# Share of batch 0's score-maximum units run inside the projection loop

A Trainium2 kernel in raw Bass, reviewed for correctness before it was run.

## The reference

~~~python
import numpy as np
import jax
import jax.numpy as jnp
def _softmax(x, axis=-1):
    return jax.nn.softmax(x, axis=axis)
def _gelu(x):
    return jax.nn.gelu(x, approximate=True)
def _silu(x):
    return jax.nn.silu(x)
def _sigmoid(x):
    return jax.nn.sigmoid(x)
def _layernorm(x, axis=-1, eps=1e-05):
    m = jnp.mean(x, axis=axis, keepdims=True)
    v = jnp.var(x, axis=axis, keepdims=True)
    return (x - m) / jnp.sqrt(v + eps)
def _scatter_add(tgt, idx, src, axis=0):
    return tgt.at[idx].add(src)
def _segment_sum(src, seg, n):
    return jax.ops.segment_sum(src, seg, n)
kernel_name = 'mk_prb_d1_jaxref_r4_d2ff12'
def setup_inputs(seed: int=0):
    np.random.seed(seed)
    _w = jnp.asarray
    def _L0_attn_setup():
        import jax, jax.numpy as jnp
        import numpy as np
        B, S, E, H = (2, 512, 256, 16)
        D = E // H
        NEG_INF = -1e+30
        def alibi_slopes(n_head):
            return jnp.asarray([2.0 ** (-8.0 * (i + 1) / n_head) for i in range(n_head)], dtype=jnp.float32)
        key = jax.random.key(seed)
        ks = jax.random.split(key, 5)
        scale = 0.02
        return {'x': jax.random.normal(ks[0], (B, S, E), dtype=jnp.float32), 'W_kqv': jax.random.normal(ks[1], (E, 3 * E), dtype=jnp.float32) * scale, 'b_kqv': jnp.zeros((3 * E,), dtype=jnp.float32), 'W_proj': jax.random.normal(ks[2], (E, E), dtype=jnp.float32) * scale, 'b_proj': jnp.zeros((E,), dtype=jnp.float32), 'slopes': alibi_slopes(H)}
    _L0_attn_in = _L0_attn_setup()
    def _L0_ffn_setup():
        import jax, jax.numpy as jnp
        import numpy as np
        key = jax.random.key(seed)
        k0, k1, k2, k3 = jax.random.split(key, 4)
        B, S, D, F, E = (8, 512, 256, 512, 8)
        x = jax.random.normal(k0, (B, S, D), dtype=jnp.float32)
        Wg = jax.random.normal(k1, (D, E), dtype=jnp.float32) * 0.02
        W1 = jax.random.normal(k2, (E, D, F), dtype=jnp.float32) * 0.02
        W2 = jax.random.normal(k3, (E, F, D), dtype=jnp.float32) * 0.02
        return {'x': x, 'Wg': Wg, 'W1': W1, 'W2': W2}
    _L0_ffn_in = _L0_ffn_setup()
    _d = {'L0_attn_x': _L0_attn_in['x'], 'L0_attn_W_kqv': _L0_attn_in['W_kqv'], 'L0_attn_b_kqv': _L0_attn_in['b_kqv'], 'L0_attn_W_proj': _L0_attn_in['W_proj'], 'L0_attn_b_proj': _L0_attn_in['b_proj'], 'L0_attn_slopes': _L0_attn_in['slopes'], 'L0_ffn_Wg': _L0_ffn_in['Wg'], 'L0_ffn_W1': _L0_ffn_in['W1'], 'L0_ffn_W2': _L0_ffn_in['W2']}
    _x0 = _d['L0_attn_x']
    _d['L0_attn_x'] = jax.random.normal(jax.random.fold_in(jax.random.key(seed), 1), (8, 512, 256), dtype=_x0.dtype)
    del _x0
    return _d
def reference(L0_attn_x, L0_attn_W_kqv, L0_attn_b_kqv, L0_attn_W_proj, L0_attn_b_proj, L0_attn_slopes, L0_ffn_Wg, L0_ffn_W1, L0_ffn_W2):
    def _L0_attn_ref(x, W_kqv, b_kqv, W_proj, b_proj, slopes):
        import jax, jax.numpy as jnp
        import numpy as np
        B, S, E, H = (2, 512, 256, 16)
        D = E // H
        NEG_INF = -1e+30
        def alibi_slopes(n_head):
            return jnp.asarray([2.0 ** (-8.0 * (i + 1) / n_head) for i in range(n_head)], dtype=jnp.float32)
        b, s, e = x.shape
        kqv = x @ W_kqv + b_kqv
        k, q, v = jnp.split(kqv, 3, axis=-1)
        k = k.reshape(b, s, H, D)
        q = q.reshape(b, s, H, D)
        v = v.reshape(b, s, H, D)
        attn = jnp.einsum('bqhd,bkhd->bhqk', q, k) * (1.0 / jnp.sqrt(jnp.float32(D)))
        i = jnp.arange(s)[:, None]
        j = jnp.arange(s)[None, :]
        rel = (j - i).astype(jnp.float32)
        bias = slopes[:, None, None] * jnp.tril(rel)
        bias = jnp.where(j > i, NEG_INF, bias)
        attn = jax.nn.softmax(attn + bias[None], axis=-1)
        y = jnp.einsum('bhqk,bkhd->bqhd', attn, v).reshape(b, s, e)
        return y @ W_proj + b_proj
    def _L0_ffn_ref(x, Wg, W1, W2):
        import jax, jax.numpy as jnp
        import numpy as np
        B, S, D = x.shape
        E = Wg.shape[1]
        T = B * S
        cap = max(1, T // E)
        xt = x.reshape(T, D)
        logits = xt @ Wg
        probs = jax.nn.softmax(logits, axis=-1)
        pT = probs.T
        _, top_idx = jax.lax.top_k(pT, cap)
        sel = jnp.zeros((E, T), dtype=bool).at[jnp.arange(E)[:, None], top_idx].set(True)
        masked = jnp.where(sel, pT, -jnp.inf)
        assigned = sel.any(axis=0)
        tok2exp = jnp.where(assigned, jnp.argmax(masked, axis=0), jnp.argmax(pT, axis=0))
        weights = jnp.take_along_axis(probs, tok2exp[:, None], axis=1)[:, 0]
        out = jnp.zeros_like(xt)
        for e in range(E):
            gate = jnp.where(tok2exp == e, weights, 0.0)
            h = jax.nn.gelu(xt @ W1[e], approximate=False) @ W2[e]
            out = out + gate[:, None] * h
        return out.reshape(B, S, D)
    x = L0_attn_x
    xn = _layernorm(x, axis=-1)
    x = x + _L0_attn_ref(xn, L0_attn_W_kqv, L0_attn_b_kqv, L0_attn_W_proj, L0_attn_b_proj, L0_attn_slopes) + _L0_ffn_ref(xn, L0_ffn_Wg, L0_ffn_W1, L0_ffn_W2)
    return x
_drawn_inputs = setup_inputs
def setup_inputs(seed=0):
    import zlib
    import numpy as np
    out = dict(_drawn_inputs(seed))
    spreads = {'L0_attn_b_kqv': (0.0, 0.278), 'L0_attn_b_proj': (0.0, 0.1)}
    factors = {'L0_ffn_Wg': 4.0, 'L0_ffn_W1': 3.803, 'L0_ffn_W2': 3.721, 'L0_attn_slopes': 2.909}
    for name, (base, spread) in spreads.items():
        noise = np.random.default_rng([zlib.crc32(name.encode()), seed]).standard_normal(out[name].shape)
        drawn = base * np.exp(spread * noise) if base else spread * noise
        out[name] = jnp.asarray(drawn.astype(out[name].dtype))
    for name, factor in factors.items():
        out[name] = (out[name] * factor).astype(out[name].dtype)
    return out
~~~

## The kernel before

This version passed the check below.

Parts that the change does not touch are left out, as marked.

~~~python
from contextlib import ExitStack
import concourse.bass as bass
from concourse import mybir
F32, F16, BF16 = mybir.dt.float32, mybir.dt.float16, mybir.dt.bfloat16
I32, U32 = mybir.dt.int32, mybir.dt.uint32
ALU = mybir.AluOpType
ACT = mybir.ActivationFunctionType
AX = mybir.AxisListType.X
P = 128
B, S, E, H, D = 8, 512, 256, 16, 16
T = B * S
NT = T // P
TB = S // P
EC = E // P
X, FF = 8, 512
FC = FF // P
CAP = T // X
SLOTS = 8
AHEAD = 4
OUT_BANKS = (4, 5, 0, 1)
HID_BANKS = (2, 3, 6)
HID = len(HID_BANKS)
ROWS_FIRST = 3
TILES = NT + X
WORK = TILES - 1
HG = 4
NG = H // HG
NP = H // 2
WS = 256.0
WQ = 16.0
SCORE = 1.0 / (4.0 * WQ * WQ)
POS = 32.0
SHIFT = 32768.0
NEG = -1e30 / SCORE
FAR_Q = -60000.0
EPS = 1e-5
HALF = 64
R_DATA = 3
BLOCKS = 3
ROWS = BLOCKS * D
R_SHIFT = R_DATA + ROWS
R_FREE = R_SHIFT + 2
QROWS = ROWS + 2
FARS = HALF - R_FREE
FAR = -(-S // (2 * FARS + 1))
MID = 256
VW = D + 1
ROW = 2 * E + 4
BITS = 30
ROUTED = 4
SCATTERS = ((5, 4), (6, 4))
YN = NG + 1
NO_TOKEN = 1 << 20
UNITS = [((0, 3),), ((1, 3),), ((0, 2), (0, 0)), ((1, 2), (1, 0)), ((0, 1), (1, 1))]
NU = len(UNITS)
EARLY_FROM = 5
EARLY = 4 * (B - EARLY_FROM)
EARLY_AT = lambda n, c: 4 * (n - EARLY_FROM) + c
max_bank = lambda u: 0 if u < EARLY else 2 * (u % 2)
max_free = lambda u: u if u <= EARLY else u - 1
PIECES = [(0, (0,)), (1, (0,)), (0, (1, 3)), (1, (1, 3)), (None, (2,))]
PARTS = [(c, j) for c in range(2) for j in range(len(PIECES))]
NSJ = len(PARTS)
SLOTS_ROW = NSJ * NG
LEAD = 10
STEPS = [(0, u) for u in (1, 8, 15, 22, 29, 36)] + [(n, u) for n in range(1, ROUTED) for u in (2, 8, 14)]
at_slot = lambda n, u: (n + u // SLOTS_ROW, u % SLOTS_ROW // NSJ, u % NSJ)
COUNT_AT = {at_slot(n, u): it for it, (n, u) in enumerate(STEPS)}
TOTAL_AT = {at_slot(n, u + 5): it for it, (n, u) in enumerate(STEPS)}
TAKE_AT = {at_slot(n, u + 6): it for it, (n, u) in enumerate(STEPS)}
assert 2 * len(STEPS) == BITS
UNITS_BY = lambda n, u: min((n * SLOTS_ROW + u + LEAD) // 2, NU * NG * (B - 1))
UNITS_AT = lambda n, u: range(UNITS_BY(n, u) if n + u else 0, UNITS_BY(n, u + 1))
TURN = SLOTS_ROW - LEAD + 1
PROJECT = {(2, 2): (0, (0, 1)), (2, 3): (0, (2, 3)), (2, 5): (1, (0, 1)), (2, 6): (1, (2, 3)),
           (2, 8): (2, (0, 1)), (2, 9): (2, (2, 3)), (3, 3): (3, (0, 1)), (3, 4): (3, (2, 3))}
RESIDUAL = {(2, 4): 0, (2, 7): 1, (3, 0): 2, (3, 5): 3}
W_AT = (0, 512, 1024, 896)
W_ALL = 1280
PIECES_AT = {3: (0,), 6: (1, 2, 3)}
NQ = 4
def layer(nc, x, w_kqv, b_kqv, w_proj, b_proj, slopes, wg, w1, w2, out):
    x_t = x.rearrange("b (t p) e -> b p t e", p=P)
    qk_d = [nc.dram_tensor(f"{n}_parts", [B, 2, r, NP * S], F16, kind="Internal").ap() for n, r in (("k", ROWS), ("q", QROWS))]
    xa_d = nc.dram_tensor("x_plus_attention", [T, E], F32, kind="Internal").ap()
    ws_d = nc.dram_tensor("expert_parts", [X, P, 2, 2, 1024], F16, kind="Internal").ap()
    xs_d = nc.dram_tensor("sorted_rows", [TILES * P, ROW], F16, kind="Internal").ap()
    xs_words = xs_d.bitcast(I32)
    out_rows = out.rearrange("b s e -> (b s) e")
    xa_t = xa_d.rearrange("(b t p) e -> b p t e", p=P, t=TB)
    with ExitStack() as ctx:
        def sb(name, shape, dt):
            return ctx.enter_context(nc.sbuf_tensor(name, shape, dt))
        def sem(name):
            return ctx.enter_context(nc.semaphore(name))
        def sems(name, n=2):
            return [sem(f"{name}{i}") for i in range(n)]
        ps = ctx.enter_context(nc.psum_tensor("ps", [P, 8, 512], F32))
        bank = [ps[:, i, :] for i in range(8)]
        id16 = sb("id16", [P, P], F16)
        idb = sb("idb", [P, P], BF16)
        idf = sb("idf", [P, P], F32)
        ones = sb("ones", [P, P], BF16)
        tri = sb("tri", [P, P], BF16)
        own = sb("own", [P, P], BF16)
        maxmask = sb("maxmask", [P, P], BF16)
        bits = sb("bits", [P, BITS // 2, 3], U32)
        epst = sb("epst", [P, 1], F32)
        seg = sb("seg", [P, X, NT], F32)
        rank8 = sb("rank8", [P, X, NT], F32)
        lim = sb("lim", [P, X, NT], F32)
        sno = sb("sno", [P, TILES, X], F32)
        iot = sb("iot", [P, TILES * X], I32)
        tok = sb("tok", [P, NT], I32)
        w_h = sb("w_h", [P, EC, 3 * E + X], F16)
        w_l = sb("w_l", [P, EC, 3 * E + X], F16)
        bqk = sb("bqk", [P, 4], F32)
        wp = sb("wp", [P, NG, E], F32)
        sl = sb("sl", [P, 7, H], F32)
        slb = sb("slb", [P, 3, H], F16)
        qs = sb("qs", [P, 2, 2, NP, S], F16)
        ks = sb("ks", [P, 2, NP, S], F16)
        pr_all = sb("pr_all", [P, 8, W_ALL], F32)
        vt = sb("vt", [P, B, TB, H, VW], F32)
        xnp = sb("xnp", [P, NT, ROW], F16)
        ysb = sb("ysb", [P, 2, S], F32)
        yt = sb("yt", [P, S // 32, 32], F32)
        rec = sb("rec", [P, S // 32], F32)
        rec_wide = sb("rec_wide", [P, S], F32)
        yn = sb("yn", [P, YN, S], F32)
        xr = sb("xr", [P, TB, E], F32)
        mx = sb("mx", [P, 2, 2, NP, TB], F32)
        cc = sb("cc", [HALF, 2, P], F16)
        w_low = sb("w_low", [P, 2, 512], F16)
        lg = sb("lg", [P, NT, X], F32)
        pe8 = sb("pe8", [P, NT, X], F32)
        pr = sb("pr", [P, X, NT], F32)
        thr8 = sb("thr8", [P, X], F32)
        thr = sb("thr", [P, 1], F32)
        cand = sb("cand", [P, 3], F32)
        cnt1 = sb("cnt1", [P, 3], BF16)
        hit = sb("hit", [P, X, NT], BF16)
        cnt = sb("cnt", [P, X], BF16)
        acc = sb("acc", [P, 3], U32)
        r32 = sb("r32", [P, 6, NT], F32)
        r8 = sb("r8", [P, 6, X], F32)
        rr = [sb(f"rr{i}", [P, X, NT], F32) for i in range(3)]
        gtb = sb("gtb", [P, X, NT], BF16)
        prt = rr[0][:, :, :].rearrange("p e t -> p (e t)")
        third = rr[1][:, :, :].bitcast(BF16)[:, :, 0:NT]
        prt_e = prt.rearrange("p (e t) -> p e t", e=X)
        pos = sb("pos", [P, NT], I32)
        ecmp = sb("ecmp", [P, TILES, X], F32)
        eidf = sb("eidf", [P, TILES], F32)
        place = sb("place", [P, SLOTS], F32)
        codes = sb("codes", [P, TILES // SLOTS], I32)
        bvs = w_low[:, :, :].rearrange("p a b -> p (a b)").bitcast(F32)[:, 0:NG * 32].rearrange("p (g c) -> p g c", g=NG)
        posi = rec_wide[:, :].bitcast(I32)
        c_rows = ysb[:, 0, :].bitcast(F16)[:, 0:S]
        K_POS, K_ONES = slice(0, 3), slice(32, 34)
        K_FAR, Q_FAR = slice(64, 64 + 2 * FARS), slice(96, 96 + 2 * FARS)
        wk_f = yn[:, :, :].rearrange("p a b -> p (a b)")[:, 0:EC * (3 * E + X)].rearrange("p (k c) -> p k c", k=EC)
        flat = pr_all[:, :, :].rearrange("p a b -> p (a b)")
        at = [0]
        def cut(n_bytes, dt, pattern=None, **dims):
            n = n_bytes // 4
            v = flat[:, at[0]:at[0] + n]
            at[0] += n
            assert at[0] <= 8 * W_ALL
            v = v if dt == F32 else v.bitcast(dt)
            return v.rearrange(pattern, **dims) if pattern else v
        xin = [cut(4096, F32, "p (t e) -> p t e", t=TB) for _ in range(3)]
        xn = cut(4096, F32, "p (t e) -> p t e", t=TB)
        xt = [cut(4096, F16, "p (a k n) -> p a k n", a=2, k=EC) for _ in range(2)]
        pt = [[cut(2048, F16, "p (s n) -> p s n", s=2) for _ in range(4)] for _ in range(2)]
        old = [w[:, :, :].rearrange("p k c -> p (k c)") for w in (w_h, w_l)]
        wq = [w[:, 0:1024].bitcast(F32) for w in old]
        wq_part = [(w[:, 1024:1536], w_low[:, j, :]) for j, w in enumerate(old)]
        token = sb("token", [P, 8, 2], I32)
        bst = sb("bst", [P, TB, 6], F32)
        mv = sb("mv", [P, TB, 2], F32)
        std = sb("std", [P, TB], F32)
        rstd = sb("rstd", [P, TB], F32)
        w1_sb = xnp[:, :, :].rearrange("p a b -> p (a b)")[:, 0:X * 2 * 1024] \
            .rearrange("p (x a w) -> p x a w", x=X, a=2)
        w2_h = vt[:, 0:4].rearrange("p b t h w -> p (b t h w)").bitcast(F16)[:, 0:X * 1024] \
            .rearrange("p (x w) -> p x w", x=X)
        w2_l = qs[:, 0].rearrange("p a c n -> p (a c n)").rearrange("p (x w) -> p x w", x=X)
        at[0] = 0
        xT = cut(8 * 4 * P * 2, F16, "p (q a c) -> p q a c", q=8, a=4)
        hg = cut(HID * FF * 4, F32, "p (q c) -> p q c", q=HID)
        hh = cut(HID * 2 * FF * 2, F16, "p (q a c) -> p q a c", q=HID, a=2)
        assert at[0] <= 4 * W_ALL
        at[0] = 4 * W_ALL
        xg = cut(8 * E * 4, F32, "p (q c) -> p q c", q=8)
        ob = cut(8 * E * 4, F32, "p (q c) -> p q c", q=8)
        empty = ecmp[:, :, :].rearrange("p a b -> p (a b)").bitcast(F16)[:, 0:ROW]
        const_made = sem("const_made")
        pool_step = sem("pool_step")
        w_in, sl_in, cst_in = sem("w_in"), sem("sl_in"), sem("cst_in")
        dve_step = sem("dve_step")
        act_step = sem("act_step")
        w_split = sem("w_split")
        x_in, x_free = sems("x_in", 3), sem("x_free")
        stats = sem("stats")
        std_made = sem("std_made")
        xn_made, xw_made = sem("xn_made"), sem("xw_made")
        t_made, t_used = sem("t_made"), sem("t_used")
        qk_made, hi_made, lo_made = sem("qk_made"), sem("hi_made"), sem("lo_made")
        parts_out = [sems(f"parts_out{p}_", 4) for p in range(2)]
        v_made, v_used = sem("v_made"), sem("v_used")
        we_in, we_hi, we_lo, we_out = sems("we_in"), sem("we_hi"), sem("we_lo"), sems("we_out")
        sl_made, al_made, rows_in = sem("sl_made"), sem("al_made"), sems("rows_in", 3)
        lg_made, exp8, pr_made = sem("lg_made"), sem("exp8"), sem("pr_made")
        grp_in = [sems(f"grp_in{p}_", NG) for p in range(2)]
        xr_in, xa_out = sem("xr_in"), sem("xa_out")
        sm_made, max_made = sem("sm_made"), sem("max_made")
        ct_made, c_made, c_in = sem("ct_made"), sem("c_made"), sems("c_in")
        s_made, exp_made, sel_made = sem("s_made"), sem("exp_made"), sem("sel_made")
        y_zero, y_made, y_copied, y_normal = sem("y_zero"), sem("y_made"), sem("y_copied"), sem("y_normal")
        pj_made, xadd_made = sem("pj_made"), sem("xadd_made")
        cnt_made, tot_made = sem("cnt_made"), sem("tot_made")
        rt_dve, rt_pe = sem("rt_dve"), sem("rt_pe")
        pos_made, scattered, list_init, w1_in, w2_in = sem("pos_made"), sem("scattered"), sem("list_init"), sem("w1_in"), sem("w2_in")
        xs_in, xT_in, h_made, hg_made, hh_made, hl_made, o_made, ob_made = (
            sems("xs_in", SLOTS), sems("xT_in", SLOTS), sem("h_made"), sem("hg_made"), sem("hh_made"),
            sem("hl_made"), sem("o_made"), sem("ob_made"))
        xg_in, ob_out = sems("xg_in", SLOTS), sems("ob_out", SLOTS)
        rec_made = sem("rec_made")
        consts = sem("consts")
        apart = sem("apart")
        zrows_in, bvs_zero, bias_made, wp_made = sem("zrows_in"), sem("bvs_zero"), sem("bias_made"), sem("wp_made")
        zeros, marks_read, tot_read = sem("zeros"), sem("marks_read"), sem("tot_read")
        prt_made, thr_made = sem("prt_made"), sem("thr_made")
        block = ctx.enter_context(nc.Block())
        def after(eng, signal, value):
            if not isinstance(value, int) or value > 0:
                eng.wait_ge(signal, value)
        def wait_apart(eng, signal, value):
            eng.wait_ge(signal, value)
            eng.sem_inc(apart, 1)
        def halves(st, rows):
            return [st[HALF * e + rows.start:HALF * e + rows.stop] for e in range(2)]
        @block.sync
        def _(sp):
            sp.dma_start(xin[0], x_t[0]).then_inc(x_in[0], 16)
            sp.dma_start(wk_f[:, :, 0:3 * E], w_kqv.rearrange("(k p) c -> p k c", p=P)).then_inc(w_in, 16)
            sp.dma_start(wk_f[:, :, 3 * E:], wg.rearrange("(k p) c -> p k c", p=P)).then_inc(w_in, 16)
            for c in range(4):
                sp.dma_start(bqk[:, c:c + 1], b_kqv[c * P:(c + 1) * P].rearrange("(h d) -> d h", d=D),
                             allow_slow_non_contiguous=True).then_inc(w_in, 16)
            sp.dma_start(sl[0:3, 0, :], slopes.partition_broadcast(3)).then_inc(sl_in, 16)
            sp.wait_ge(const_made, 11)
            for j in range(HG):
                sp.dma_start(wp[32 * j:32 * j + D, :, :],
                             w_proj.rearrange("(g j d) n -> j d g n", g=NG, d=D)[j]).then_inc(cst_in, 16)
# ... lines 257 to 406 left out
        def _(pool):
# ... lines 408 to 509 left out
            for n in range(B):
# ... lines 511 to 513 left out
                for g in range(NG):
                    G = NG * n + g
# ... lines 516 to 565 left out
        def _(act):
# ... lines 567 to 627 left out
            for n in range(B):
                for g in range(NG):
                    G = NG * n + g
# ... lines 631 to 657 left out
        def _(dve):
# ... lines 659 to 723 left out
            for n in range(B):
# ... lines 725 to 728 left out
                for c in range(4):
                    dve.wait_ge(hi_made, 4 * n + c + 1)
                    dve.scalar_tensor_tensor(out=pt[n % 2][c][:, 1, :], in0=bank[2 + c], scalar=bqk[:, c:c + 1],
                                             in1=pt[n % 2][c][:, 0, :], op0=ALU.add, op1=ALU.subtract).then_inc(lo_made, 1)
                    if n >= EARLY_FROM:
                        row_max(0, EARLY_AT(n, c) // NU, EARLY_AT(n, c) % NU)
                if n < B - 1:
# ... lines 736 to 798 left out
            TT = lambda *a, **k: mark(dve.tensor_tensor(*a, **k))
# ... lines 800 to 916 left out
        def _(pe):
# ... lines 918 to 960 left out
            W = (w_h, w_l)
            for n in range(B):
                pe.wait_ge(t_used, 2 * n + 2)
                xt_n = xt[n % 2]
                for c in range(4):
                    after(pe, lo_made, 4 * (n - 1) + c + 1)
                    six(bank[2 + c], lambda a_, k: W[a_][:, k, c * P:(c + 1) * P],
                        lambda b_, k: xt_n[:, b_, k, :]).then_inc(qk_made, 1)
                    if (n, c) == (EARLY_FROM, 0):
                        rows_ready()
                    if n >= EARLY_FROM:
                        max_unit(0, EARLY_AT(n, c) // NU, EARLY_AT(n, c) % NU)
                for t in range(TB):
                    if n < B - 1 and t == 2:
                        if n >= EARLY_FROM:
                            pe.wait_ge(max_made, EARLY_AT(n + 1, 0))
                        turn_rows(n + 1)
# ... lines 978 to 1053 left out
            for n in range(B):
                for g in range(NG):
                    G = NG * n + g
# ... lines 1057 to 1150 left out
_INS = ['L0_attn_x', 'L0_attn_W_kqv', 'L0_attn_b_kqv', 'L0_attn_W_proj', 'L0_attn_b_proj', 'L0_attn_slopes',
        'L0_ffn_Wg', 'L0_ffn_W1', 'L0_ffn_W2']
def kernel(**inputs):
# ... lines 1154 to 1159 left out
    for name in _INS:
        a = _np.ascontiguousarray(inputs[name])
        arrays[f"in_{name}_dram"] = a
        args.append(nc.dram_tensor(f"in_{name}_dram", a.shape, _mybir.dt.from_np(a.dtype), kind="ExternalInput").ap())
    args.append(nc.dram_tensor("out_0_dram", (B, S, E), _mybir.dt.float32, kind="ExternalOutput").ap())
# ... lines 1165 to 1168 left out
~~~

## The change

The kernel needs row maxima of batch 0's scores before its attention can start. It can compute some of those maximum units between the Q/K projections of the last batches. `EARLY_FROM` names the first batch whose projection loop carries such units, one after each of its four chunks. Setting it to 8 gives `EARLY = 0`, so all twenty units of batch 0 run after the projections, alternating between PSUM banks 0 and 2.

~~~diff
--- before.py
+++ after.py
@@ -52,9 +52,9 @@
 YN = NG + 1
 NO_TOKEN = 1 << 20
 UNITS = [((0, 3),), ((1, 3),), ((0, 2), (0, 0)), ((1, 2), (1, 0)), ((0, 1), (1, 1))]
 NU = len(UNITS)
-EARLY_FROM = 5
+EARLY_FROM = 8
 EARLY = 4 * (B - EARLY_FROM)
 EARLY_AT = lambda n, c: 4 * (n - EARLY_FROM) + c
 max_bank = lambda u: 0 if u < EARLY else 2 * (u % 2)
 max_free = lambda u: u if u <= EARLY else u - 1
~~~

## The check

The check is the build for the chip, then a run in the instruction-level simulator with its race detector on. The run must end, and the outputs must be finite and agree with the reference within bounds. The ways it can end:

A. it passes
B. a data race: two accesses to the same memory (SBUF, PSUM or DRAM) that nothing orders, a PSUM bank conflict among them
C. a semaphore race: a wait that different increments can meet, or an increment or clear that is not ordered with a wait and can change what the wait sees
D. deadlock or hang: instructions wait on each other for ever, whether the build finds the cycle, the simulator stops, or the run times out
E. NaN or inf turns up in an output or on the way
F. wrong values: finite, but they differ from the reference by more than the check allows
G. a read of memory that was never written or still holds another tile's data, or an access out of bounds
H. the build refuses the kernel: no space, an operand or instruction that the hardware rules do not allow, or a check of the builder such as low-precision accumulation
I. the chip stops the program with an error

## The review, before the run

**What the constant changes.** `B` is 8, so `EARLY = 4 * (B - EARLY_FROM)` falls from 12 to 0. Every test `n >= EARLY_FROM` is false for n = 0..7. The negative values that `EARLY_AT` would give are therefore never used.

**Unit counts.** In the projection loop, PE drops 12 `max_unit` calls and DVE drops 12 `row_max` calls, so the two sides stay paired. If the omitted code after the loop starts from `EARLY`, both sides run units 0..19 there. The `sm_made` and `max_made` totals then match, and a hang is unlikely.

**Least trusted: the readiness call.** PE calls `rows_ready()` under `if (n, c) == (EARLY_FROM, 0):`.
- In the old version this fires at (5, 0), just before the first `max_unit` reads `qs` and `ks`.
- In the new version n never reaches 8, so this call is never emitted.
- No other call is visible, and no other visible use of `EARLY_FROM` handles the value `B`.

By its name and position, the function holds PE's waits for the constant score rows: positions, ones, far rows and zero fill. Their semaphores look like `rows_in` and `zrows_in`. The first unit after the loop still reads those rows.

A wait on `grp_in` would count only the transfers of the projected parts. The Trainium skill's "DMA: Bandwidth & Descriptors" says that DMAs are not ordered by sharing a queue or engine. Unless the issuing engine waited for the constant rows before issuing the group loads, their DMA writes may not be ordered before PE's matmul read. In time the bytes landed long before, so the values would be right. The race detector still sees an unordered write and read.

**Second doubt: banks 2 and 3 after the loop.** `max_free` used to give 12 for unit 12 and 12 for unit 13, the first unit in bank 2.
- On DVE, `row_max` of unit 11 follows the last `lo_made` operation of batch 7. `max_made >= 12` therefore also proved that DVE had finished reading `bank[2 + c]`.
- Now `max_free(0) = 0` and `max_free(1) = 0`, and `max_bank(1) = 2`. Unit 1 may overwrite bank 2 with no wait on `max_made`.
- Inside the loop, `after(pe, lo_made, 4 * (n - 1) + c + 1)` reaches only 28 at n = 7. Batch 7's chunks need 29..32.
- An explicit `lo_made` wait in the omitted lines would close this. Without that or another wait that covers those reads, PE writes a bank that DVE may be reading. The skill's "PSUM — Partial Sum Buffer" counts that as a collision whichever addresses are touched.

**Checked and found sound.**
- Bank 0 at the start of unit 0: `turn_rows(7)` ran at n = 6, and `pe.wait_ge(t_used, 2 * n + 2)` at n = 7 waits for 16, so all transposes have been read.
- The dropped `pe.wait_ge(max_made, EARLY_AT(n + 1, 0))` only kept `turn_rows` off a bank that an early unit still held. No early unit is left.
- Alternation with `EARLY = 0`: unit 2 returns to bank 0 with `max_free(2) = 1`, so unit 0 has been reduced. Unit 3 returns to bank 2 with a wait for 2. The recurrence is right.
- `UNITS_BY` and `UNITS_AT` schedule the 140 units of batches 1..7 and do not use the constant.
- Projection reuse: PE still waits for `lo_made` of the previous batch before each `six`, and DVE still waits for `hi_made`.
- Shapes, dtypes, addresses and rounding do not change. The same maxima are computed later, so finite wrong values or NaN are improbable.
- SBUF allocation does not depend on the constant, so the build has no new reason to refuse.

**What could save it.** The omitted code may call `rows_ready()` when `EARLY` is zero, or a transitive chain may cover the constant rows. It would also need PE to be ordered after batch 7's `lo_made` operations before unit 1. Both would have to hold.

Chances: A 0.26, B 0.58, C 0.02, D 0.07, E 0.01, F 0.02, G 0.03, H 0.01, I 0.00.

Forecast: B.

## The result

The version failed with a semaphore race.

~~~text
SemaphoreRace: The program ends on core 0 but no engine of the core is ordered after these semaphore increments. Wait for each on core 0 before the program ends (a plain Pool drain also waits for Pool's own DMAs):
  semaphore $139 rows_in0: SP (I-111) (incremented it to 16), SP (I-112) (incremented it to 32), SP (I-113) (incremented it to 48), 4 more, and last SP (I-118) (incremented it to 128)
  semaphore $141 rows_in2: SP (I-148) (incremented it to 16)
~~~

## The repair

A later version passed the same check. Against the failing version:

~~~diff
--- before.py
+++ after.py
@@ -47,19 +47,19 @@
 VW = D + 1
 ROW = 2 * E + 4
 BITS = 30
 ROUTED = 4
 SCATTERS = ((5, 4), (6, 4))
 YN = NG + 1
 NO_TOKEN = 1 << 20
 UNITS = [((0, 3),), ((1, 3),), ((0, 2), (0, 0)), ((1, 2), (1, 0)), ((0, 1), (1, 1))]
 NU = len(UNITS)
-EARLY_FROM = 8
+EARLY_FROM = 7
 EARLY = 4 * (B - EARLY_FROM)
 EARLY_AT = lambda n, c: 4 * (n - EARLY_FROM) + c
 max_bank = lambda u: 0 if u < EARLY else 2 * (u % 2)
 max_free = lambda u: u if u <= EARLY else u - 1
 PIECES = [(0, (0,)), (1, (0,)), (0, (1, 3)), (1, (1, 3)), (None, (2,))]
 PARTS = [(c, j) for c in range(2) for j in range(len(PIECES))]
 NSJ = len(PARTS)
 SLOTS_ROW = NSJ * NG
 LEAD = 10
~~~

## Why

**The lines at fault.** The one changed line sets `EARLY_FROM = 8`. Batch numbers in the projection loop come from `for n in range(B):` with `B = 8`, so n runs from 0 to 7. PE's readiness call stands under an equality test on that constant:

`if (n, c) == (EARLY_FROM, 0):`
`rows_ready()`

With the value 5 the test is true once, at n = 5, c = 0. With the value 8 it is never true. The loops are unrolled in Python, so this call puts no instructions in the program, and no other call is printed.

**How the message comes about.** The kernel declares three semaphores with `sems("rows_in", 3)`. The tool names two of them, `rows_in0` and `rows_in2`.

- On `rows_in0` it lists three SP increments, "4 more", and a last one that reaches 128. That is eight increments of 16.
- On `rows_in2` it lists one SP increment to 16.

The SP side does not depend on the constant in any printed line, and the increments still happen. At program end no engine of the core is ordered after them, so the checker objects.

The body of `rows_ready()` is not printed. That it holds the waits on these two semaphores is inferred from its name, from its place just before the first `max_unit`, and from the outcomes. The message appears when the call vanishes, and the check passes when it returns.

`rows_in1` is absent from the message, so either some engine is ordered after its increments in another way or it has none. The printed lines do not show which.

**Why it does not hang.** Lost waits cannot block anything. PE and DVE each drop their units under the same condition, `n >= EARLY_FROM`, so the pairing of units in this loop is kept.

**The repair.** The single line `EARLY_FROM = 7` is the whole repair. The equality test is true again, at n = 7, c = 0, so PE passes through `rows_ready()` before its first early unit. This puts PE after the increments again, provided the call holds the waits, as inferred above.

The same line has other effects:

- `EARLY` becomes 4, so four units of batch 0 run inside the loop of the last batch.
- For the first unit in bank 2, unit 5, `max_free(5)` is 4. DVE's `row_max` of unit 3 follows its last `lo_made` operation of batch 7, so a wait for that count would also show that banks 2 to 5 had been read. In the failing version `max_free(1)` was 0.
- The line `pe.wait_ge(max_made, EARLY_AT(n + 1, 0))` stays absent in the repaired version, since it needs both `n < B - 1` and `n >= 7`. It has no part in the cure.

A repair that keeps all units after the loop would call `rows_ready()` once after the projections, before the first unit, when `EARLY` is 0, and would have to make sure that PE waits for batch 7's `lo_made` operations before unit 1 writes bank 2 (not run).

**What is not settled.** The run reports only the unobserved increments. The instructions I-111 to I-118 and I-148 are not printed, so their destinations are unknown.

## On a chip

The end-of-program message is a checker's objection. The Trainium skill's "DMA: Bandwidth & Descriptors" says that the full completion count is what tells that a transfer has landed. Nothing shown says that stale data would be read in practice, and if the transfers were issued long before, they would probably have landed.

## The review in hindsight

The review found the cause: "In the new version n never reaches 8, so this call is never emitted." It also guessed the semaphores, `rows_in` among them. It then chose B and gave C a chance of 0.02.

The step that led to the wrong forecast is "The race detector still sees an unordered write and read." It followed the lost wait only to the bytes and took the write and the read as unordered. The other side of the pair was not examined. If `rows_ready()` held the only waits on a semaphore, its increments could be left with no engine ordered after them at the end of the program, which this checker reports as a semaphore race.

The review had argued that no other visible call existed, so the same reasoning led to increments that nobody waits for. The predicted data race rested on destinations and later waits that are not printed, whereas orphaned increments needed the lost wait and nothing in the omitted lines that orders an engine after them.

The second doubt, about bank 2, was worked out correctly from the printed lambdas, but the run reports no bank conflict.

## What to carry to other kernels

When a tuning constant is moved to the end of its range, look for every equality test on it inside a loop. A one-time wait hung on such a test can disappear with nothing else in the diff to show it.
For each wait that a change removes, ask two things: which bytes it protected, and whether any engine still waits for that semaphore's increments. This checker rejects a program that ends with DMA increments that no engine is ordered after.
